# A change to a kernel

A Trainium2 kernel in raw Bass. Each change is traced through the code before it is run; then its result is given, and at the end why.

## The inputs

From the reference program:

~~~python
kernel_name = 'mk_decoder_preln_d1_seqx_r4_e3e38f'
~~~

The reference program's inputs, by name, type and shape:

~~~text
x: float32 [8, 112, 512]
ctx_2048: float32 [8, 375, 512]
L0_attn_Wq: float32 [512, 512]
L0_attn_Wkv: float32 [512, 256]
L0_attn_Wo: float32 [512, 512]
L0_attn_bo: float32 [512]
L0_xattn_q_w: float32 [512, 512]
L0_xattn_q_b: float32 [512]
L0_xattn_k_w: float32 [512, 512]
L0_xattn_k_b: float32 [512]
L0_xattn_v_w: float32 [512, 512]
L0_xattn_v_b: float32 [512]
L0_xattn_k_img_w: float32 [512, 512]
L0_xattn_k_img_b: float32 [512]
L0_xattn_v_img_w: float32 [512, 512]
L0_xattn_v_img_b: float32 [512]
L0_xattn_o_w: float32 [512, 512]
L0_xattn_o_b: float32 [512]
L0_xattn_norm_q_w: float32 [512]
L0_xattn_norm_k_w: float32 [512]
L0_xattn_norm_k_img_w: float32 [512]
L0_ffn_Wg: float32 [8, 512, 512]
L0_ffn_Wu: float32 [8, 512, 512]
L0_ffn_Wd: float32 [8, 512, 512]
L0_ffn_Wr: float32 [512, 8]
L0_ffn_temperature: float32 [1]
~~~

## The kernel

This version passes the check below. Parts that the changes do not touch are left out, as marked.

~~~python
from contextlib import ExitStack
import numpy as np
import concourse.bass as bass
from concourse import mybir
F32 = mybir.dt.float32
F32R = mybir.dt.float32r
ALU = mybir.AluOpType
ACT = mybir.ActivationFunctionType
AX = mybir.AxisListType
P = 128
B, S, D = 8, 112, 512
C = D // P
NH, HD = 16, 32
G = 4
R = NH // G
IMG, CTX = 257, 375
TXT = CTX - IMG
IMGP = IMG + 1
KEYS = IMGP + TXT
TILE = [P, P, KEYS - 2 * P]
CKEYS = 3 * P
TB = 4
TXTN = TB * TXT
HALF = B // 2 * S
E, F = 8, 512
FC = F // P
NT = B * S // P
NTOK = B * S
# ... lines 29 to 31 left out
WRP = 72
# ... lines 33 to 38 left out
def due(value):
    return not isinstance(value, int) or value > 0
class Count:
    def __init__(self):
        self.base, self.n = 0, 0
    def next(self):
        self.n += 1
        return self.base + self.n
    def enter(self, i, first, per):
        self.start, self.per = self.base + self.n, per
        self.base, self.n = self.start + (i - first) * per, 0
    def leave(self, rounds):
        assert self.n == self.per, (self.n, self.per)
        self.base, self.n = self.start + rounds * self.per, 0
def decoder(nc, x, ctxT, ctx_txt, ctx_last, wkv, wo_attn, bo8, wkT, wkiT, wvT, wviT, wqT, woT, ob, cols,
            wg, wu, wd, wr, out):
    with ExitStack() as ctx:
        base = 16640
        end = 229368
        def at(name, offset, shape, dt=F32):
            size = int(np.prod(shape[1:])) * 4
            assert base + offset + size <= end and offset % 32 == 0, (name, offset, size)
            return nc.alloc_sbuf_tensor_at(name, list(shape), dt, offset=base + offset)
        def pair(name, offset, shape):
            size = int(np.prod(shape[1:])) * 4
            return at(name + "_hi", offset, shape, F32R), at(name + "_lo", offset + size, shape, F32R)
        def sem(name):
            return ctx.enter_context(nc.semaphore(name))
        ident = at("ident", 0, [P, P])
        ones = at("ones", 512, [P, P])
        col = at("col", 1024, [P, NCOLS])
        wr_raw = at("wr_raw", 1184, [P, C, E])
# ... lines 71 to 73 left out
        mv = at("mv", 1728, [S, B, 2])
        lnx, lnr0, lna, rstd = (at(n, 1792 + 32 * i, [S, B]) for i, n in enumerate(("lnx", "lnr0", "lna", "rstd")))
        rm = at("rm", 1920, [S, B])
        meanT = at("meanT", 1952, [P, C, B])
        vT = at("vT", 2080, [P, B])
        vrep = at("vrep", 2112, [P, G, B])
# ... lines 80 to 86 stand in the diff
        wk_hi, wk_lo = pair("wk", VV0, [P, C, D])
        txt_raw = [at(f"txt_raw{t}", VV0 + 16384 + 7552 * t, [P, C, TXTN]) for t in range(2)]
        txt_hi, txt_lo = pair("txt", VV0 + 31488, [P, C, TXTN])
        A0 = QF0
        wki_hi, wki_lo = pair("wki", A0, [P, C, D])
        wv_hi, wv_lo = pair("wv", A0 + 16384, [P, C, D])
        wvi_hi, wvi_lo = pair("wvi", A0 + 32768, [P, C, D])
        woA = at("woA", A0 + 32768, [P, G, D])
        wvA = at("wvA", A0 + 40960, [P, C, P])
        rep = at("rep", A0 + 43008, [P, G, R, HD])
        o8 = at("o8", A0 + 45056, [B, D])
        CT0 = A0 + 49152
        ctx_hi, ctx_lo = zip(*(pair(f"ctx{i}", CT0 + 12288 * i, [P, C, CKEYS]) for i in range(2)))
        w_slot = [at(f"w_slot{i}", CT0 + 8192 * i, [P, C, D]) for i in range(2)]
        ctx_raw = [at(f"ctx_raw{i}", CT0 + 24576 + 6144 * i, [P, C, CKEYS]) for i in range(2)]
        wk_raw = at("wk_raw", CT0 + 24576, [P, C, D])
        KS0 = CT0 + 36864
        ksq, ksum, kx, kr0, ka = (at(n, KS0 + 1504 * i, [P, KEYS]) for i, n in enumerate(("ksq", "ksum", "kx", "kr0", "ka")))
        sel = at("sel", CT0 + 16384, [B, B, S])
        QF = at("QF", QF0, [P, C, NTOK])
        X1 = QF0 + 14336
        xt1_hi, xt1_lo = pair("xt1", X1, [P, C, NTOK])
        wq_hi, wq_lo = pair("wq", X1 + 28672, [P, C, D])
        qsq, qsum, qx, qr0, qa = (at(n, X1 + 45056 + 1792 * i, [P, HALF]) for i, n in enumerate(("qsq", "qsum", "qx", "qr0", "qa")))
# ... lines 111 to 146 stand in the diff
        d_txt = [sem(f"d_txt{t}") for t in range(2)]
        d_w = [sem(f"d_w{i}") for i in range(2)]
        d_ctx = [sem(f"d_ctx{i}") for i in range(2)]
        d_e = [sem(f"d_e{k}") for k in range(3)]
        const_ones = sem("const_ones")
        const_ident = sem("const_ident")
        const_sel = sem("const_sel")
        dve_own = sem("dve_own")
# ... lines 155 to 206 left out
        s_mm = sem("s_mm")
# ... lines 208 to 211 left out
        t_mm = sem("t_mm")
        pt_hi_done = sem("pt_hi_done")
        pt_lo_done = sem("pt_lo_done")
        vs_hi_done = sem("vs_hi_done")
        vs_lo_done = sem("vs_lo_done")
        pv_mm = sem("pv_mm")
        diag_done = sem("diag_done")
        wo_hi_done = sem("wo_hi_done")
        wo_lo_done = sem("wo_lo_done")
        ot_hi_done = sem("ot_hi_done")
        ot_lo_done = sem("ot_lo_done")
        o_mm = sem("o_mm")
        x2_done = sem("x2_done")
        ln2_x = sem("ln2_x")
        ln2_r = sem("ln2_r")
        ln2_done = sem("ln2_done")
        xn2_done = sem("xn2_done")
# ... lines 229 to 234 stand in the diff
        zt_done = sem("zt_done")
        zz_mm = sem("zz_mm")
        z_done = sem("z_done")
        r_act = sem("r_act")
        r_dve = sem("r_dve")
        e_hi_done = sem("e_hi_done")
        e_lo_done = sem("e_lo_done")
# ... lines 242 to 252 left out
        def mm3(pe, o, wh, wl, xh, xl, first, last):
            pe.matmul(o, wh, xh, start=first, stop=False)
            pe.matmul(o, wh, xl, start=False, stop=False)
            return pe.matmul(o, wl, xh, start=False, stop=last)
        def f(t):
            return t.bitcast(F32)
# ... lines 259 to 262 left out
        n_acc = 1 + sum(1 for i in range(1, NTOK) if i % S == 0 or i % P == 0)
        block = ctx.enter_context(nc.Block())
        @block.sync
        def _(sp):
            sp.dma_start(wk_raw[:], wkT).then_inc(d_wk, 16)
            sp.dma_start(txt_raw[0][:], ctx_txt[0]).then_inc(d_txt[0], 16)
            sp.dma_start(X[:], x.rearrange("b q d -> q b d")).then_inc(d_x, 16)
            sp.dma_start(col[:], cols).then_inc(d_small, 16)
            sp.dma_start(wr_raw[:], wr.rearrange("(c p) e -> p c e", p=P)).then_inc(d_wr, 16)
            sp.dma_start(txt_raw[1][:], ctx_txt[1]).then_inc(d_txt[1], 16)
            sp.dma_start(wvA[:], wkv.rearrange("(c p) n -> p c n", p=P)[:, :, P:2 * P]).then_inc(d_attn, 16)
            sp.dma_start(woA[:], wo_attn.rearrange("(g p) n -> p g n", p=P)).then_inc(d_attn, 16)
            sp.dma_start(o8[:], bo8).then_inc(d_attn, 16)
            sp.dma_start(w_slot[0][:], wkiT).then_inc(d_w[0], 16)
            sp.dma_start(w_slot[1][:], wvT).then_inc(d_w[1], 16)
            sp.wait_ge(w_lo_done, 1)
            sp.dma_start(w_slot[0][:], wviT).then_inc(d_w[0], 16)
            sp.wait_ge(wk_lo_done, 1)
            def load_ctx(b, i, par):
                if due(b - 1):
                    sp.wait_ge(ctx_lo_done, b - 1)
                sp.dma_start(ctx_raw[par][:], ctxT[ds(b, 1)].rearrange("a p c n -> (a p) c n")).then_inc(d_ctx[par], 16)
            load_ctx(0, 0, 0)
            load_ctx(1, 0, 1)
            pairs(sp, 1, B // 2, load_ctx)
            if due(B - 1):
                sp.wait_ge(ctx_lo_done, B - 1)
            sp.dma_start(ctx_raw[0][:, :, 0:P], ctx_last).then_inc(d_ctx[0], 16)
            sp.wait_ge(vl_mm, 1)
            sp.dma_start(wq_raw[:], wqT).then_inc(d_wq, 16)
            sp.dma_start(ob_sb[:], ob).then_inc(d_ob, 16)
            sp.wait_ge(vl_done, 1)
            sp.wait_ge(v_evac, 3 * B)
            for b in range(B):
# ... lines 297 to 318 stand in the diff
                    sp.wait_ge(acc_done, NT * (E - 1) + j + 1)
                sp.dma_start(out[j * P:(j + 1) * P, :], acc[:, j, :]).then_inc(d_out, 16)
            sp.wait_ge(d_out, 16 * NT)
        @block.tensor
        def _(pe):
            def ktxt(u):
# ... lines 325 to 327 left out
                if due(u - 3):
                    pe.wait_ge(k_evac, u - 3)
                for k in range(C):
                    mm = mm3(pe, ps[:, c, 0:TXTN], wk_hi[:, k, c * P:(c + 1) * P], wk_lo[:, k, c * P:(c + 1) * P],
                             txt_hi[:, k, :], txt_lo[:, k, :], k == 0, k == C - 1)
                mm.then_inc(ktxt_mm, 1)
# ... lines 334 to 345 left out
            for c in range(C):
                mm = pe.matmul(ps[:, 5, 0:B], wvA[:, c, :], meanT[:, c, :], start=(c == 0), stop=(c == C - 1))
# ... lines 348 to 350 left out
            for g in range(G):
                mm = pe.matmul(ps[:, 6, g * B:(g + 1) * B], rep[:, g, :, :].rearrange("p r d -> p (r d)"), vT[:, :],
# ... lines 353 to 356 left out
            for g in range(G):
                mm = pe.matmul(ps[0:B, 7, :], vrep[:, g, :], woA[:, g, :], start=(g == 0), stop=(g == G - 1))
# ... lines 359 to 371 left out
            def values(b, par, t, last=False):
# ... lines 373 to 375 left out
                for k in range(C):
                    mm = mm3(pe, ps[:, 4 + t, :], ctx_hi[par][:, k, t * P:(t + 1) * P],
                             ctx_lo[par][:, k, t * P:(t + 1) * P], wh[:, k, :], wl[:, k, :], k == 0, k == C - 1)
                mm.then_inc(vl_mm if last else v_mm, 1)
            def project(b, i, par, first=False):
                pe.wait_ge(ctx_lo_done, b + 1)
                for c in range(C):
                    pe.wait_ge(k_evac, 5 + 4 * b + c)
                    for k in range(C):
                        mm = mm3(pe, ps[:, c, 0:IMGP], wki_hi[:, k, c * P:(c + 1) * P], wki_lo[:, k, c * P:(c + 1) * P],
# ... lines 386 to 399 left out
            def transpose_x(b, src, bank, done, free, out_sem):
                pe.wait_ge(done, b + 1)
                if due(b - 1):
                    pe.wait_ge(free, b - 1)
                for c in range(C):
                    mm = pe.transpose(ps[:, bank, c * S:(c + 1) * S], src[b % 2][:, c * P:(c + 1) * P], ident[0:S, 0:S])
                mm.then_inc(out_sem, 1)
# ... lines 407 to 417 left out
            for u in range(2 * C):
# ... lines 419 to 422 left out
                for k in range(C):
                    mm = mm3(pe, ps[:, 2 + c, 0:HALF], wq_hi[:, k, c * P:(c + 1) * P], wq_lo[:, k, c * P:(c + 1) * P],
                             xt1_hi[:, k, h * HALF:(h + 1) * HALF], xt1_lo[:, k, h * HALF:(h + 1) * HALF],
                             k == 0, k == C - 1)
                mm.then_inc(q_mm, 1)
# ... lines 428 to 430 left out
            def scores(n, g, a):
                pe.wait_ge(sk_hi, 2 * n + 2)
                pe.wait_ge(sk_klo, n + 1)
                pe.wait_ge(sk_qlo, n + 1)
                if due(8 * (n - 1) + 4 * a + 4):
                    pe.wait_ge(exp_done, 8 * (n - 1) + 4 * a + 4)
                s = g % 2
                for i, (x_, k_) in enumerate(((qs_hi, ks_hi), (qs_hi, ks_lo), (qs_lo, ks_hi))):
                    for r in (2 * a, 2 * a + 1):
                        rows = slice(HD * r, HD * r + HD)
                        mm = pe.matmul(ps[0:S, r, 0:KEYS], x_[s][rows, :], k_[s][rows, :], start=(i == 0), stop=(i == 2))
                mm.then_inc(s_mm, 1)
            def turn(n, g, t):
                m = 3 * n + t
                pe.wait_ge(norm_done, 4 * n + 4)
                if due(m - 1):
                    pe.wait_ge(pt_lo_done, m - 1)
                k = TILE[t]
                for r in range(R):
                    mm = pe.transpose(ps[0:k, 4 + (g + t) % 2, r * S:(r + 1) * S], prob[g][:, r, t * P:t * P + k],
                                      ident[0:S, 0:S])
                mm.then_inc(t_mm, 1)
            def pv(n, g, t):
                m = 3 * n + t
                pe.wait_ge(vs_lo_done, n + 1)
# ... lines 456 to 503 stand in the diff
                if due(n - 1):
                    pe.wait_ge(hf_done, n - 1)
                for w, bank, done in ((eg, c % 2, gate_mm), (eu, 2 + c % 2, up_mm)):
                    for k in range(C):
                        mm = mm3(pe, ps[:, bank, 0:nt], w[par][0][:, k, c * P:(c + 1) * P], w[par][1][:, k, c * P:(c + 1) * P],
                                 xt_hi[:, k, t0:t0 + nt], xt_lo[:, k, t0:t0 + nt], k == 0, k == C - 1)
                    mm.then_inc(done, 1)
            def down(e, par, part):
                pe.wait_ge(h_lo_done, 8 * e + 4 * part + 4)
                for j in range(4 * part, (4, NT)[part]):
                    d = NT * e + j
                    if due(d - 1):
                        pe.wait_ge(acc_done, d - 1)
                    for k in range(FC):
                        mm = mm3(pe, ps[:, 4 + (par + j) % 2, :], h_hi[:, k, j * P:(j + 1) * P], h_lo[:, k, j * P:(j + 1) * P],
                                 ed[par][0][:, k, :], ed[par][1][:, k, :], k == 0, k == FC - 1)
                    mm.then_inc(down_mm, 1)
            def expert(e, i, par, last=False):
                for c in range(1, FC):
                    gate_up(e, par, 0, c)
                gate_up(e, par, 1, 0)
                pe.wait_ge(e_lo_done, 3 * e + 3)
                down(e, par, 0)
                for c in range(1, FC):
                    gate_up(e, par, 1, c)
                if not last:
                    pe.wait_ge(e_lo_done, 3 * e + 5)
# ... lines 531 to 551 stand in the diff
            down(0, 0, 0)
            for c in range(1, FC):
                gate_up(0, 0, 1, c)
            pe.wait_ge(e_lo_done, 5)
            gate_up(1, 1, 0, 0)
            down(0, 0, 1)
            expert(1, 0, 1)
            pairs(pe, 1, E // 2 - 1, expert)
            expert(E - 2, 0, 0)
            expert(E - 1, 0, 1, True)
        @block.scalar
        def _(act):
            own = Count()
            act.preload_act_table_set("natural_log_exp_and_others")
            def hi(o, i):
                return act.activation(o, i, ACT.Copy)
# ... lines 568 to 572 left out
            hi(wk_hi[:], wk_raw[:]).then_inc(wk_hi_done, 1)
            act.wait_ge(d_txt[0], 16)
            hi(txt_hi[:], txt_raw[0][:]).then_inc(txt_hi_done, 1)
# ... lines 576 to 658 left out
            def stage_kq(b, g):
                n = 4 * b + g
                if due(2 * n - 2):
                    act.wait_ge(s_mm, 2 * n - 2)
                act.activation(ks_hi[g % 2][:, :], KT[:, g, ds(b, 1), :].rearrange("p a n -> p (a n)"),
                               ACT.Copy).then_inc(sk_hi, 1)
                act.activation(qs_hi[g % 2][:, :], QF[:, g, ds(b * S, S)], ACT.Copy).then_inc(sk_hi, 1)
            def stage_v(b, g):
                n = 4 * b + g
                if due(3 * n - 3):
                    act.wait_ge(pv_mm, 3 * n - 3)
                act.activation(vs_hi[g % 2][:, :, :],
                               VV[:, ds(b, 1), :, g * P:(g + 1) * P].rearrange("p a t n -> p (a t) n"),
                               ACT.Copy).then_inc(vs_hi_done, 1)
            def exps(n, g, a):
                act.wait_ge(max_done, 4 * n + 2 * a + 2)
                if due(3 * n - 9):
                    act.wait_ge(t_mm, 3 * n - 9)
                for r in (2 * a, 2 * a + 1):
                    for kind, (k0, k1) in enumerate(((0, IMG), (IMGP, KEYS))):
                        act.activation(prob[g][:, r, k0:k1], ps[0:S, r, k0:k1], ACT.Exp, bias=nmax[:, g, r, kind:kind + 1],
                                       accum_out=psums[:, g, r, kind:kind + 1]).then_inc(exp_done, 1)
# ... lines 681 to 702 stand in the diff
            stage_kq(0, 1)
# ... lines 704 to 733 stand in the diff
                    act.wait_ge(x2t_mm, c + 1)
                    hi(xt_hi[:, :, c * S:(c + 1) * S], ps[:, 4 + c % 2, 0:C * S].rearrange("p (c n) -> p c n", c=C))\
                        .then_inc(xt_hi_done, 1)
                if b + 2 < B:
                    split_o(b + 2)
                if b <= B:
                    c = b - 1
                    act.wait_ge(ln2_x, b)
                    root(lnr0[:, c:b], lnx[:, c:b]).then_inc(ln2_r, 1)
                    act.wait_ge(ln2_done, b)
                    if due(c - 1):
# ... lines 745 to 760 stand in the diff
            act.activation(zone[:], dist[:], ACT.Exp, scale=-1.0 / 0.1).then_inc(r_act, 1)
            act.activation(fb[:], dist[:], ACT.Exp, scale=-1.0 / 0.3).then_inc(r_act, 1)
            def unit(n, nt):
                act.wait_ge(gate_mm, n + 1)
                if due(n - 1):
                    act.wait_ge(hf_done, n - 1)
                return nt
            def gate_up(e, part, c, first=False):
                n = 8 * e + 4 * part + c
                t0, nt = PART[part]
                unit(n, nt)
                act.activation(silu[c % 2][:, 0:nt], ps[:, c % 2, 0:nt], ACT.Silu).then_inc(silu_done, 1)
                act.wait_ge(hf_done, n + 1)
                if due(NT * e - 3 if part == 0 else NT * e):
                    act.wait_ge(down_mm, NT * e - 3 if part == 0 else NT * e)
                hi(h_hi[:, c, t0:t0 + nt], hf[c % 2][:, 0:nt]).then_inc(h_hi_done, 1)
            def expert(e, i, par, last=False):
                for c in range(1, FC):
                    gate_up(e, 0, c)
                    if not last:
                        if due(NT * e):
                            act.wait_ge(down_mm, NT * e)
# ... lines 783 to 787 left out
            act.wait_ge(d_acc, 16 * n_acc)
            act.wait_ge(xt_lo_done, B)
# ... lines 790 to 796 left out
        def _(dve):
            own = Count()
            def lo(o, i, hi_):
                return dve.tensor_tensor(o, i, f(hi_), ALU.subtract)
# ... lines 801 to 903 left out
            for b in range(B + 1):
# ... lines 905 to 909 left out
                if b >= 1:
                    c = b - 1
                    dve.wait_ge(xt1_hi_done, c + 1)
                    lo(xt1_lo[:, :, c * S:(c + 1) * S], ps[:, c % 2, 0:C * S].rearrange("p (c n) -> p c n", c=C), xt1_hi[:, :, c * S:(c + 1) * S]).then_inc(xt1_lo_done, 1)
            for h in range(2):
# ... lines 915 to 917 left out
                dve.tensor_scalar(qx[:], ps[:, 6 + h, 0:HALF], 1.0 / D, RMS_EPS, ALU.mult, ALU.add).then_inc(qx_done, 1)
# ... lines 919 to 924 left out
            def q_lo(b, g):
                n = 4 * b + g
                dve.wait_ge(sk_hi, 2 * n + 2)
                lo(qs_lo[g % 2][:, :], QF[:, g, ds(b * S, S)], qs_hi[g % 2][:, :]).then_inc(sk_qlo, 1)
            def v_lo(b, g):
                n = 4 * b + g
                dve.wait_ge(vs_hi_done, n + 1)
                lo(vs_lo[g % 2][:, :, :], VV[:, ds(b, 1), :, g * P:(g + 1) * P].rearrange("p a t n -> p (a t) n"), vs_hi[g % 2][:, :, :]).then_inc(vs_lo_done, 1)
            def maxima(n, g, a):
                dve.wait_ge(s_mm, 2 * n + a + 1)
                for kind, (k0, k1) in enumerate(((0, IMG), (IMGP, KEYS))):
                    dve.tensor_reduce(nmax[:, g, 2 * a:2 * a + 2, kind], ps[0:S, 2 * a:2 * a + 2, k0:k1], AX.X, ALU.max,
                                      negate=True).then_inc(max_done, 1)
            def reciprocals(n, g, a):
                dve.wait_ge(exp_done, 8 * n + 4 * a + 4)
                dve.reciprocal(prec[:, g, 2 * a:2 * a + 2, :], psums[:, g, 2 * a:2 * a + 2, :]).then_inc(rec_done, 1)
# ... lines 941 to 947 stand in the diff
                for r in range(R):
# ... lines 949 to 976 stand in the diff
            for a in range(2):
# ... lines 978 to 991 stand in the diff
                    dve.wait_ge(o_mm, b)
                    dve.tensor_tensor(X[:, c, :], ps[0:S, c % 4, :], X[:, c, :], ALU.add).then_inc(x2_done, 1)
                    dve.wait_ge(x2_done, b)
                    ln_sums([c])
                    dve.tensor_scalar(lnx[:, c:b], mv[:, c, 1:2], LN_EPS, None, ALU.add).then_inc(ln2_x, 1)
                if b >= 3:
                    t = b - 3
# ... lines 999 to 1017 stand in the diff
            dve.wait_ge(zz_mm, 1)
            dve.tensor_scalar(z[:].rearrange("p t e -> p (t e)"), ps[:, 6, 0:NT * E], itemp, None, ALU.mult).then_inc(r_dve, 1)
            dve.wait_ge(r_act, 1)
            dve.tensor_scalar(inh[:], inh[:], 1.0, None, ALU.add).then_inc(dve_own, 1)
            dve.wait_ge(dve_own, own.next())
            dve.reciprocal(inh[:], inh[:]).then_inc(dve_own, 1)
            dve.wait_ge(dve_own, own.next())
            dve.tensor_scalar(dist[:], inh[:], -ZONE_MID, None, ALU.add).then_inc(dve_own, 1)
            dve.wait_ge(dve_own, own.next())
            dve.tensor_scalar(rnk[:], dist[:], -1.0, None, ALU.mult).then_inc(dve_own, 1)
            dve.wait_ge(dve_own, own.next())
            dve.tensor_tensor(dist[:], dist[:], rnk[:], ALU.max).then_inc(r_dve, 1)
            dve.wait_ge(r_dve, 2)
            dve.tensor_scalar(rnk[:], inh[:], ZONE_LO, None, ALU.is_ge).then_inc(dve_own, 1)
            dve.wait_ge(dve_own, own.next())
            dve.scalar_tensor_tensor(rnk[:], inh[:], ZONE_HI, rnk[:], ALU.is_le, ALU.mult).then_inc(dve_own, 1)
            dve.wait_ge(dve_own, own.next())
            dve.wait_ge(r_act, 3)
            dve.tensor_tensor(wtok[:], zone[:], rnk[:], ALU.mult).then_inc(dve_own, 1)
            dve.wait_ge(dve_own, own.next())
            dve.tensor_reduce(s1[:], wtok[:], AX.X, ALU.add).then_inc(dve_own, 1)
            dve.wait_ge(dve_own, own.next())
            dve.tensor_scalar(s1[:], s1[:], 1e-8, None, ALU.is_lt).then_inc(dve_own, 1)
# ... lines 1041 to 1043 left out
            dve.tensor_tensor(rank2[:], fb_j, fb_e, ALU.is_gt).then_inc(dve_own, 1)
            dve.wait_ge(dve_own, own.next())
            dve.tensor_reduce(rnk[:], rank2[:], AX.X, ALU.add).then_inc(dve_own, 1)
# ... lines 1047 to 1077 left out
            def gate_up(e, part, c):
                n = 8 * e + 4 * part + c
                t0, nt = PART[part]
                dve.wait_ge(silu_done, n + 1)
                dve.wait_ge(up_mm, n + 1)
                if due(n - 1):
                    dve.wait_ge(h_hi_done, n - 1)
                if due(n - 1):
                    dve.wait_ge(h_lo_done, n - 1)
                dve.tensor_tensor(hf[c % 2][:, 0:nt], silu[c % 2][:, 0:nt], ps[:, 2 + c % 2, 0:nt], ALU.mult)\
                   .then_inc(hf_done, 1)
                dve.wait_ge(h_hi_done, n + 1)
                lo(h_lo[:, c, t0:t0 + nt], hf[c % 2][:, 0:nt], h_hi[:, c, t0:t0 + nt]).then_inc(h_lo_done, 1)
# ... lines 1091 to 1116 left out
        def _(pool):
# ... lines 1118 to 1178 left out
            for i in range(4):
                ins = pool.memset(prob[i][:, :, IMG:IMGP], 0.0)
            ins.then_inc(pool_own, 1)
            pool.wait_ge(pool_own, own.next())
            def k_lo(b, g):
                n = 4 * b + g
                pool.wait_ge(sk_hi, 2 * n + 1)
                pool.tensor_tensor(ks_lo[g % 2][:, :], KT[:, g, ds(b, 1), :].rearrange("p a n -> p (a n)"),
                                   f(ks_hi[g % 2][:, :]), ALU.subtract).then_inc(sk_klo, 1)
            def normalise(n, g, a):
                pool.wait_ge(rec_done, 2 * n + a + 1)
                for kind, (k0, k1) in enumerate(((0, IMG), (IMGP, KEYS))):
# ... lines 1191 to 1226 stand in the diff
         "cols", "wg", "wu", "wd", "wr")
def lay_out(i):
    c = np.asarray(i["ctx_2048"])
    t = c.transpose(0, 2, 1).reshape(B, C, P, CTX).transpose(0, 2, 1, 3)
    ctxT = np.zeros((B, P, C, CKEYS), c.dtype)
    ctxT[..., :IMG] = t[..., :IMG]
    ctxT[..., IMGP:KEYS] = t[..., IMG:]
# ... lines 1234 to 1236 left out
    def wT(w):
        return np.asarray(w).T.reshape(C, P, D).transpose(1, 0, 2)
# ... lines 1239 to 1260 left out
~~~

## The check

Each version is built for the chip and then run in the instruction-level simulator with its race detector on. The run must end, and the outputs must be finite and agree with the reference within bounds. A version can fail by a data race, a semaphore race, a deadlock, NaN or inf, wrong values, a read of memory that it has not written, or a refusal by the build. The simulator fills memory that was never written with NaN and refuses most reads of bytes that still belong to an earlier tile. The race detector takes semaphore waits and drains, with what follows from them, as order. Queue order serves between TensorE's matmuls and transposes, except in the row-tile case below; on another engine it does not order a compute instruction's write after an earlier compute instruction's read, whatever the distance. It also counts as data races, when nothing orders them, two engines on one PSUM bank and 32-partition quadrant, reads included; two matmuls from different row tiles of one tiling mode into one bank and quadrant; and two Pool instructions in which different Q7 cores both read or both write the same 16 partitions, the cores being counted from each operand's start partition. A wait on an engine's compute instruction covers its earlier compute instructions. Most reads of SBUF or PSUM bytes last written under another tensor's name are refused, padding included.

## Change 1, to the kernel above

~~~diff
--- before.py
+++ after.py
@@ -80,7 +80,6 @@
         mcorr = at("mcorr", 2240, [P, B])
         vlast = at("vlast", 2496, [B, D])
         tril = at("tril", 5120, [P, E, E])
-        zT = at("zT", 1536, [E, NTOK])
         KT0, VV0, QF0 = 5376, 5376 + 48128, 5376 + 48128 + 49152
         KT = at("KT", KT0, [P, C, B, KEYS])
         VV = at("VV", VV0, [P, B, 3, D])
@@ -111,36 +110,35 @@
         xn1 = [at(f"xn1_{i}", X1 + 54016 + 2048 * i, [S, D]) for i in range(2)]
         wq_raw = at("wq_raw", X1 + 58112, [P, C, D])
         ob_sb = at("ob_sb", X1 + 66304, [S, D])
-        prob = [at(f"prob{i}", X1 + 6016 * i, [S, R, KEYS]) for i in range(4)]
-        a1 = X1 + 24064
-        pt_hi, pt_lo = zip(*(pair(f"pt{i}", a1 + 3584 * i, [P, R * S]) for i in range(2)))
-        ks_hi, ks_lo = zip(*(pair(f"ks{i}", a1 + 7168 + 3008 * i, [P, KEYS]) for i in range(2)))
-        vs_hi, vs_lo = zip(*(pair(f"vs{i}", a1 + 13184 + 3072 * i, [P, 3, P]) for i in range(2)))
-        qs_hi, qs_lo = zip(*(pair(f"qs{i}", a1 + 19328 + 896 * i, [P, S]) for i in range(2)))
-        nmax, psums, prec = (at(n, a1 + 21120 + 128 * i, [S, G, R, 2]) for i, n in enumerate(("nmax", "psums", "prec")))
-        wo_hi, wo_lo = pair("wo", a1 + 21504, [P, C, D])
-        wo_raw = at("wo_raw", a1 + 37888, [P, C, D])
-        ot_hi, ot_lo = zip(*(pair(f"ot{i}", X1 + o, [P, C, S]) for i, o in enumerate((33792, 37376, 40960, 61952))))
-        nmr = at("nmr", a1 + 50176, [S, B])
-        xn2 = [at(f"xn2_{i}", a1 + 46080 + 2048 * i, [S, D]) for i in range(2)]
-        X0 = end - base - 16384
-        X = at("X", X0 // 32 * 32, [S, B, D])
-        w0 = KT0
-        xt_hi, xt_lo = pair("xt", w0 + 49152, [P, C, NTOK])
-        acc = at("acc", w0 + 77824, [P, NT, D])
-        h_hi, h_lo = pair("h", w0 + 92160, [P, FC, NTOK])
-        e_raw = [at(f"e_raw{i}", w0 + 120832 + 8192 * i, [P, C, D]) for i in range(3)]
-        eg, eu, ed = ([pair(f"{n}{i}", w0 + (0, 145408)[i] + 16384 * k, [P, C, D]) for i in range(2)]
-                      for k, n in enumerate(("eg", "eu", "ed")))
-        M0 = w0 + 194560
-        silu = [at(f"silu{i}", M0 + 2048 * i, [P, 4 * P]) for i in range(2)]
-        hf = [at(f"hf{i}", M0 + 4096 + 2048 * i, [P, 4 * P]) for i in range(2)]
-        r0 = M0 + 8192
+        pt_hi, pt_lo = zip(*(pair(f"pt{i}", X1 + 3584 * i, [P, R * S]) for i in range(3)))
+        qs_hi, qs_lo = zip(*(pair(f"qs{i}", X1 + 10752 + 896 * i, [P, S]) for i in range(2)))
+        nmax, psums, prec = (at(n, X1 + 12544 + 128 * i, [S, G, R, 2]) for i, n in enumerate(("nmax", "psums", "prec")))
+        nmr = at("nmr", X1 + 12928, [S, B])
+        wo_raw = at("wo_raw", QF0 + 28672, [P, C, D])
+        prob = [at(f"prob{i}", QF0 + 36864 + 6016 * i, [S, R, KEYS]) for i in range(4)]
+        wo_hi, wo_lo = pair("wo", QF0 + 60928, [P, C, D])
+        ks_hi, ks_lo = zip(*(pair(f"ks{i}", QF0 + 77312 + 3008 * i, [P, KEYS]) for i in range(2)))
+        vs_hi, vs_lo = zip(*(pair(f"vs{i}", QF0 + 83328 + 3072 * i, [P, 3, P]) for i in range(2)))
+        xn2 = [at(f"xn2_{i}", QF0 + 89472 + 2048 * i, [S, D]) for i in range(2)]
+        X0 = (end - base - 16384) // 32 * 32
+        X = at("X", X0, [S, B, D])
+        ot_hi, ot_lo = zip(*(pair(f"ot{i}", VV0 + 16384 + 3584 * i, [P, C, S]) for i in range(4)))
+        r0 = QF0 + 77312
+        zT = at("zT", X1, [E, NTOK])
         wr_hi, wr_lo = pair("wr", r0, [P, C, WRP])
-        rank2 = at("rank2", r0, [P, NT, E, E])
-        (z, inh, dist, zone, fb, rnk, wtok) = (at(n, r0 + 2304 + 224 * i, [P, NT, E])
-                                               for i, n in enumerate(("z", "inh", "dist", "zone", "fb", "rnk", "wtok")))
-        s1, s2 = (at(n, r0 + 3872 + 32 * i, [P, NT]) for i, n in enumerate(("s1", "s2")))
+        rank2 = at("rank2", r0 + 2304, [P, NT, E, E])
+        z, inh, dist, zone, fb, rnk = (at(n, r0 + 4096 + 224 * i, [P, NT, E])
+                                       for i, n in enumerate(("z", "inh", "dist", "zone", "fb", "rnk")))
+        s1, s2 = (at(n, r0 + 5440 + 32 * i, [P, NT]) for i, n in enumerate(("s1", "s2")))
+        xt_hi, xt_lo = pair("xt", KT0, [P, C, NTOK])
+        acc = at("acc", KT0 + 28672, [P, NT, D])
+        silu = [at(f"silu{i}", KT0 + 43008 + 2048 * i, [P, 4 * P]) for i in range(2)]
+        wtok = at("wtok", KT0 + 47104, [P, NT, E])
+        h_hi, h_lo = pair("h", QF0, [P, FC, NTOK])
+        e_raw = [at(f"e_raw{i}", QF0 + 28672 + 8192 * i, [P, C, D]) for i in range(3)]
+        eu, ed, eg = ([pair(f"{n}{i}", (VV0, QF0 + 53248)[i] + 16384 * k, [P, C, D]) for i in range(2)]
+                      for k, n in enumerate(("eu", "ed", "eg")))
+        hf = [at(f"hf{i}", QF0 + 102400 + 2048 * i, [P, 4 * P]) for i in range(2)]
         ps = ctx.enter_context(nc.psum_tensor("ps", [P, 8, 512], F32))
         (d_wk, d_x, d_small, d_attn, d_wq, d_ob, d_wo, d_acc, d_wr, d_out, d_vl) = (
             sem(n) for n in ("d_wk", "d_x", "d_small", "d_attn", "d_wq", "d_ob", "d_wo", "d_acc", "d_wr", "d_out", "d_vl"))
@@ -229,6 +227,7 @@
         x2t_mm = sem("x2t_mm")
         xt_hi_done = sem("xt_hi_done")
         xt_lo_done = sem("xt_lo_done")
+        wr_zero = sem("wr_zero")
         wr_hi_done = sem("wr_hi_done")
         wr_lo_done = sem("wr_lo_done")
         z_mm = sem("z_mm")
@@ -297,22 +296,25 @@
                 sp.dma_start(VV[0:1, b, 2, :], vlast[b:b + 1, :]).then_inc(d_vl, 16)
             sp.wait_ge(q_fin, 8)
             sp.dma_start(wo_raw[:], woT).then_inc(d_wo, 16)
-            sp.wait_ge(pv_mm, 3 * B * G)
+            sp.wait_ge(wo_lo_done, 1)
             def load_e(e, i, par):
                 for k, w in enumerate((wg, wu, wd)):
                     if due(3 * e + k - 2):
                         sp.wait_ge(e_lo_done, 3 * e + k - 2)
+                    if isinstance(e, int) and 3 * e + k == 1:
+                        sp.wait_ge(t_mm, 3 * B * G)
                     sp.dma_start(e_raw[k][:], w[ds(e, 1)].rearrange("a (c p) n -> p (a c) n", p=P)).then_inc(d_e[k], 16)
             load_e(0, 0, 0)
-            load_e(1, 0, 1)
-            sp.wait_ge(x2_done, B)
             flat = 0
             while flat < NTOK:
                 b, s = divmod(flat, S)
                 t, p = divmod(flat, P)
                 n = min(S - s, P - p)
+                if s == 0:
+                    sp.wait_ge(x2_done, b + 1)
                 sp.dma_start(acc[p:p + n, t, :], X[s:s + n, b, :]).then_inc(d_acc, 16)
                 flat += n
+            load_e(1, 0, 1)
             pairs(sp, 1, E // 2, load_e)
             for j in range(NT):
                 if due(NT * (E - 1) + j + 1):
@@ -456,48 +458,63 @@
                 pe.wait_ge(pt_lo_done, m + 1)
                 if due(4 * (n - 1)):
                     pe.wait_ge(diag_done, 4 * (n - 1))
-                k, v, p, o = TILE[t], g % 2, (g + t) % 2, ps[:, 6 + g % 2, 0:R * S]
+                k, v, p, o = TILE[t], g % 2, t, ps[:, 6 + g % 2, 0:R * S]
                 mm = mm3(pe, o, vs_hi[v][0:k, t, :], vs_lo[v][0:k, t, :], pt_hi[p][0:k, :], pt_lo[p][0:k, :],
                          t == 0, t == 2)
                 mm.then_inc(pv_mm, 1)
-            def attend(b, ahead=2):
+            def project_out(b):
+                pe.wait_ge(ot_lo_done, b + 1)
+                if due(b - 3):
+                    pe.wait_ge(x2_done, b - 3)
+                for k in range(C):
+                    mm = mm3(pe, ps[0:S, b % 4, :], ot_hi[b % 4][:, k, :], ot_lo[b % 4][:, k, :],
+                             wo_hi[:, k, :], wo_lo[:, k, :], k == 0, k == C - 1)
+                mm.then_inc(o_mm, 1)
+            def attend(b, first=False, last=False):
                 for g in range(G):
-                    n, more = 4 * b + g, g + 2 < G or ahead
-                    n2, g2 = n + 2, (g + 2) % G
-                    turn(n, g, 0)
-                    turn(n, g, 1)
-                    if more:
-                        scores(n2, g2, 0)
-                    pv(n, g, 0)
-                    turn(n, g, 2)
-                    pv(n, g, 1)
-                    if more:
-                        scores(n2, g2, 1)
-                    pv(n, g, 2)
+                    n = 4 * b + g
+                    for t in range(3):
+                        turn(n, g, t)
+                        if t < 2 and not (last and g + 2 >= G):
+                            scores(n + 2, (g + 2) % G, t)
+                        if not (first and 3 * g + t < 2):
+                            back = (t - 2) // 3
+                            pv(n + back, (g + back) % G, (t - 2) % 3)
             pe.wait_ge(q_evac, 8)
             pe.wait_ge(xt1_lo_done, B)
             for n in range(2):
                 for a in range(2):
                     scores(n, n, a)
             pe.wait_ge(qx_done, 2)
-            attend(0)
+            attend(0, first=True)
             with pe.Fori(1, B - 1) as b:
                 attend(b)
-            attend(B - 1, 0)
+            attend(B - 1, last=True)
             pe.wait_ge(wo_lo_done, 1)
             pe.wait_ge(exp_done, 8 * B * G)
-            pe.wait_ge(diag_done, 4 * B * G)
-            for b in range(B + 2):
+            project_out(0)
+            pv(B * G - 1, G - 1, 1)
+            project_out(1)
+            pv(B * G - 1, G - 1, 2)
+            def logits(h):
+                pe.wait_ge(wr_lo_done, 1)
+                pe.wait_ge(xt_lo_done, B // 2 * (h + 1))
+                pe.wait_ge(diag_done, 4 * B * G)
+                for k in range(C):
+                    mm = mm3(pe, ps[0:WRP, 6 + h, 0:HALF], wr_hi[:, k, :], wr_lo[:, k, :],
+                             xt_hi[:, k, h * HALF:(h + 1) * HALF], xt_lo[:, k, h * HALF:(h + 1) * HALF], k == 0, k == C - 1)
+                mm.then_inc(z_mm, 1)
+            for b in range(2, B + 2):
                 if b < B:
-                    pe.wait_ge(ot_lo_done, b + 1)
-                    if due(b - 3):
-                        pe.wait_ge(x2_done, b - 3)
-                    for k in range(C):
-                        mm = mm3(pe, ps[0:S, b % 4, :], ot_hi[b % 4][:, k, :], ot_lo[b % 4][:, k, :],
-                                 wo_hi[:, k, :], wo_lo[:, k, :], k == 0, k == C - 1)
-                    mm.then_inc(o_mm, 1)
-                if b >= 2:
-                    transpose_x(b - 2, xn2, 4 + b % 2, xn2_done, xt_lo_done, x2t_mm)
+                    project_out(b)
+                if b == B:
+                    logits(0)
+                transpose_x(b - 2, xn2, 4 + b % 2, xn2_done, xt_lo_done, x2t_mm)
+            logits(1)
+            pe.wait_ge(zt_done, 2)
+            for j in range(NT):
+                mm = pe.transpose(ps[:, 6, j * E:(j + 1) * E], zT[:, j * P:(j + 1) * P], ident[0:E, 0:E])
+            mm.then_inc(zz_mm, 1)
             def gate_up(e, par, part, c):
                 n = 8 * e + 4 * part + c
                 t0, nt = PART[part]
@@ -531,21 +548,9 @@
                     gate_up(e + 1, 1 - par, 0, 0)
                 down(e, par, 1)
             pe.wait_ge(xt_lo_done, B)
+            pe.wait_ge(x2_done, B)
             pe.wait_ge(e_lo_done, 2)
-            gate_up(0, 0, 0, 0)
-            pe.wait_ge(wr_lo_done, 1)
-            pe.wait_ge(diag_done, 4 * B * G)
-            for h in range(2):
-                for k in range(C):
-                    mm = mm3(pe, ps[0:WRP, 6 + h, 0:HALF], wr_hi[:, k, :], wr_lo[:, k, :],
-                             xt_hi[:, k, h * HALF:(h + 1) * HALF], xt_lo[:, k, h * HALF:(h + 1) * HALF], k == 0, k == C - 1)
-                mm.then_inc(z_mm, 1)
-            gate_up(0, 0, 0, 1)
-            pe.wait_ge(zt_done, 2)
-            for j in range(NT):
-                mm = pe.transpose(ps[:, 6, j * E:(j + 1) * E], zT[:, j * P:(j + 1) * P], ident[0:E, 0:E])
-            mm.then_inc(zz_mm, 1)
-            for c in range(2, FC):
+            for c in range(FC):
                 gate_up(0, 0, 0, c)
             gate_up(0, 0, 1, 0)
             pe.wait_ge(e_lo_done, 3)
@@ -681,22 +686,33 @@
             def pt_hi_part(n, g, t):
                 m, k = 3 * n + t, TILE[t]
                 act.wait_ge(t_mm, m + 1)
-                if due(m - 1):
-                    act.wait_ge(pv_mm, m - 1)
-                hi(pt_hi[(g + t) % 2][0:k, :], ps[0:k, 4 + (g + t) % 2, 0:R * S]).then_inc(pt_hi_done, 1)
-            def attend(b, left=3):
+                if due(m - 2):
+                    act.wait_ge(pv_mm, m - 2)
+                hi(pt_hi[t][0:k, :], ps[0:k, 4 + (g + t) % 2, 0:R * S]).then_inc(pt_hi_done, 1)
+            def split_o(b):
+                if due(b - 3):
+                    act.wait_ge(o_mm, b - 3)
+                hi(ot_hi[b % 4][:, :, :], QF[:, :, b * S:(b + 1) * S]).then_inc(ot_hi_done, 1)
+            def attend(b, last=False):
                 for g in range(G):
                     n = 4 * b + g
                     pt_hi_part(n, g, 0)
+                    if not last or g + 1 < G:
+                        exps(n + 1, (g + 1) % G, 1)
+                    else:
+                        split_o(1)
                     pt_hi_part(n, g, 1)
-                    if g + 3 < G or left:
+                    if not last or g + 3 < G:
                         stage_kq(b + (g + 3) // G, (g + 3) % G)
-                    if g + 1 < G or left:
+                    if last and g == G - 1:
+                        split_o(2)
+                    pt_hi_part(n, g, 2)
+                    if not last or g + 2 < G:
+                        exps(n + 2, (g + 2) % G, 0)
+                    elif g == 2:
+                        split_o(0)
+                    if not last or g + 1 < G:
                         stage_v(b + (g + 1) // G, (g + 1) % G)
-                    pt_hi_part(n, g, 2)
-                    if g + 2 < G or left:
-                        for a in range(2):
-                            exps(n + 2, (g + 2) % G, a)
             act.wait_ge(k_fin, 8 * B)
             act.wait_ge(q_fin, 8)
             stage_kq(0, 0)
@@ -704,30 +720,20 @@
             act.wait_ge(d_vl, 16 * B)
             stage_v(0, 0)
             act.wait_ge(qx_done, 2)
-            for n in range(2):
-                for a in range(2):
-                    exps(n, n, a)
+            for n, a in ((0, 0), (0, 1), (1, 0)):
+                exps(n, n, a)
             stage_kq(0, 2)
             act.wait_ge(d_wo, 16)
             hi(wo_hi[:], wo_raw[:]).then_inc(wo_hi_done, 1)
             attend(0)
             with act.Fori(1, B - 1) as b:
                 attend(b)
-            attend(B - 1, 0)
+            attend(B - 1, last=True)
             def split_e(e, par, k, count):
                 if due(count):
                     act.wait_ge(d_e[k], count)
                 w = (eg, eu, ed)[k]
                 act.activation(w[par][0][:], e_raw[k][:], ACT.Copy).then_inc(e_hi_done, 1)
-            def split_o(b):
-                if due(b - 3):
-                    act.wait_ge(o_mm, b - 3)
-                hi(ot_hi[b % 4][:, :, :], QF[:, :, b * S:(b + 1) * S]).then_inc(ot_hi_done, 1)
-            act.wait_ge(pv_mm, 3 * B * G)
-            act.wait_ge(diag_done, 4 * B * G)
-            act.wait_ge(wo_lo_done, 1)
-            for b in range(3):
-                split_o(b)
             for b in range(1, B + 3):
                 if b >= 3:
                     c = b - 3
@@ -745,16 +751,17 @@
                         act.wait_ge(x2t_mm, c - 1)
                     act.activation(xn2[c % 2][:], X[:, c, :], ACT.Identity, bias=nmr[:, c:b],
                                    scale=rstd[:, c:b]).then_inc(xn2_done, 1)
-                if b in (4, 6, 8):
-                    split_e(0, 0, b // 2 - 2, 16)
-            act.wait_ge(d_wr, 16)
-            act.wait_ge(wr_hi_done, 1)
-            act.wait_ge(xt_lo_done, B)
-            act.wait_ge(d_acc, 16 * n_acc)
-            hi(wr_hi[:, :, 0:E], wr_raw[:, :, :]).then_inc(wr_hi_done, 1)
-            for h in range(2):
-                act.wait_ge(z_mm, h + 1)
-                act.activation(zT[:, h * HALF:(h + 1) * HALF], ps[0:E, 6 + h, 0:HALF], ACT.Copy).then_inc(zt_done, 1)
+                if b in (2, 4, 8):
+                    split_e(0, 0, (2, 4, 8).index(b), 16)
+                if b == 6:
+                    act.wait_ge(wr_zero, 1)
+                    act.wait_ge(d_wr, 16)
+                    hi(wr_hi[:, :, 0:E], wr_raw[:, :, :]).then_inc(wr_hi_done, 1)
+                if b == B:
+                    act.wait_ge(z_mm, 1)
+                    act.activation(zT[:, 0:HALF], ps[0:E, 6, 0:HALF], ACT.Copy).then_inc(zt_done, 1)
+            act.wait_ge(z_mm, 2)
+            act.activation(zT[:, HALF:NTOK], ps[0:E, 7, 0:HALF], ACT.Copy).then_inc(zt_done, 1)
             act.wait_ge(r_dve, 1)
             act.activation(inh[:], z[:], ACT.Exp, scale=-1.0).then_inc(r_act, 1)
             act.wait_ge(r_dve, 2)
@@ -941,7 +948,7 @@
             def pt_lo_part(n, g, t):
                 m, k, s = 3 * n + t, TILE[t], (g + t) % 2
                 dve.wait_ge(pt_hi_done, m + 1)
-                lo(pt_lo[s][0:k, :], ps[0:k, 4 + s, 0:R * S], pt_hi[s][0:k, :]).then_inc(pt_lo_done, 1)
+                lo(pt_lo[t][0:k, :], ps[0:k, 4 + s, 0:R * S], pt_hi[t][0:k, :]).then_inc(pt_lo_done, 1)
             def diagonal(b, g):
                 n = 4 * b + g
                 dve.wait_ge(pv_mm, 3 * n + 3)
@@ -949,28 +956,27 @@
                     rows = slice(HD * r, HD * r + HD)
                     dve.tensor_scalar(QF[rows, g, ds(b * S, S)], ps[rows, 6 + g % 2, r * S:(r + 1) * S], vbsum[rows, g:g + 1],
                                       None, ALU.add).then_inc(diag_done, 1)
-            def attend(b, left=3):
+            def attend(b, first=False, last=False):
                 for g in range(G):
                     n = 4 * b + g
                     pt_lo_part(n, g, 0)
+                    if not last or g + 1 < G:
+                        reciprocals(n + 1, (g + 1) % G, 0)
+                    v_lo(b, g)
+                    if not (first and g < 2):
+                        diagonal(b - (g < 2), (g - 2) % G)
                     pt_lo_part(n, g, 1)
-                    if g + 1 < G or left:
+                    if not last or g + 1 < G:
                         reciprocals(n + 1, (g + 1) % G, 1)
-                    if g + 2 < G or left:
+                    if not last or g + 2 < G:
                         maxima(n + 2, (g + 2) % G, 0)
                     pt_lo_part(n, g, 2)
-                    if g + 1 < G or left:
-                        v_lo(b + (g + 1) // G, (g + 1) % G)
-                    if g + 3 < G or left:
+                    if not last or g + 2 < G:
+                        maxima(n + 2, (g + 2) % G, 1)
+                    if not last or g + 3 < G:
                         q_lo(b + (g + 3) // G, (g + 3) % G)
-                    if g + 2 < G or left:
-                        maxima(n + 2, (g + 2) % G, 1)
-                    diagonal(b, g)
-                    if g + 2 < G or left:
-                        reciprocals(n + 2, (g + 2) % G, 0)
             q_lo(0, 0)
             q_lo(0, 1)
-            v_lo(0, 0)
             dve.wait_ge(q_fin, 8)
             for a in range(2):
                 maxima(0, 0, a)
@@ -978,14 +984,19 @@
                 maxima(1, 1, a)
             reciprocals(0, 0, 0)
             reciprocals(0, 0, 1)
-            reciprocals(1, 1, 0)
             q_lo(0, 2)
             dve.wait_ge(wo_hi_done, 1)
             lo(wo_lo[:], wo_raw[:], wo_hi[:]).then_inc(wo_lo_done, 1)
-            attend(0)
+            attend(0, first=True)
             with dve.Fori(1, B - 1) as b:
                 attend(b)
-            attend(B - 1, 0)
+            attend(B - 1, last=True)
+            diagonal(B - 1, 2)
+            dve.wait_ge(s_mm, 2 * B * G)
+            dve.memset(f(wr_hi[:]), 0.0).then_inc(dve_own, 1)
+            dve.wait_ge(dve_own, own.next())
+            dve.memset(f(wr_lo[:]), 0.0).then_inc(wr_zero, 1)
+            diagonal(B - 1, 3)
             for b in range(1, B + 3):
                 c = b - 1
                 if b <= B:
@@ -999,19 +1010,16 @@
                     dve.wait_ge(xt_hi_done, t + 1)
                     lo(xt_lo[:, :, t * S:(t + 1) * S], ps[:, 4 + t % 2, 0:C * S].rearrange("p (c n) -> p c n", c=C),
                        xt_hi[:, :, t * S:(t + 1) * S]).then_inc(xt_lo_done, 1)
+                if b == B - 1:
+                    dve.wait_ge(wr_hi_done, 1)
+                    dve.wait_ge(wr_zero, 1)
+                    lo(wr_lo[:, :, 0:E], wr_raw[:, :, :], wr_hi[:, :, 0:E]).then_inc(wr_lo_done, 1)
                 if b <= B:
                     dve.wait_ge(ln2_r, b)
                     refine(rstd[:, c:b], lnr0[:, c:b], lna[:, c:b], lnx[:, c:b]).then_inc(dve_own, 1)
                     dve.wait_ge(dve_own, own.next())
                     dve.scalar_tensor_tensor(nmr[:, c:b], mv[:, c, 0:1], -1.0, rstd[:, c:b], ALU.mult, ALU.mult)\
                        .then_inc(ln2_done, 1)
-            dve.wait_ge(d_acc, 16 * n_acc)
-            dve.wait_ge(xn2_done, B)
-            dve.memset(f(wr_hi[:]), 0.0).then_inc(dve_own, 1)
-            dve.wait_ge(dve_own, own.next())
-            dve.memset(f(wr_lo[:]), 0.0).then_inc(wr_hi_done, 1)
-            dve.wait_ge(wr_hi_done, 2)
-            dve.tensor_tensor(wr_lo[:, :, 0:E], wr_raw[:, :, :], f(wr_hi[:, :, 0:E]), ALU.subtract).then_inc(wr_lo_done, 1)
             itemp = s2[:, 0:1]
             dve.reciprocal(itemp, col[:, TEMP:TEMP + 1]).then_inc(dve_own, 1)
             dve.wait_ge(dve_own, own.next())
@@ -1191,36 +1199,40 @@
                     p = prob[g][:, 2 * a:2 * a + 2, k0:k1]
                     pool.tensor_tensor(p, p, prec[:, g, 2 * a:2 * a + 2, kind:kind + 1].to_broadcast([S, 2, k1 - k0]), ALU.mult)\
                         .then_inc(norm_done, 1)
-            def attend(b, left=3):
+            def attend(b, last=False):
                 for g in range(G):
                     n = 4 * b + g
-                    if g + 1 < G or left:
+                    if not last or g + 1 < G:
+                        normalise(n + 1, (g + 1) % G, 0)
                         normalise(n + 1, (g + 1) % G, 1)
-                    if g + 3 < G or left:
+                    if not last or g + 3 < G:
                         k_lo(b + (g + 3) // G, (g + 3) % G)
-                    if g + 2 < G or left:
-                        normalise(n + 2, (g + 2) % G, 0)
             k_lo(0, 0)
             k_lo(0, 1)
             normalise(0, 0, 0)
             normalise(0, 0, 1)
-            normalise(1, 1, 0)
             k_lo(0, 2)
             attend(0)
             with pool.Fori(1, B - 1) as b:
                 attend(b)
-            attend(B - 1, 0)
+            attend(B - 1, last=True)
             def o_lo(b):
                 pool.wait_ge(ot_hi_done, b + 1)
                 pool.tensor_tensor(ot_lo[b % 4][:, :, :], QF[:, :, b * S:(b + 1) * S], f(ot_hi[b % 4][:, :, :]), ALU.subtract)\
                     .then_inc(ot_lo_done, 1)
             def e_lo(e, par):
-                for k, w in enumerate((eg, eu, ed)):
-                    pool.wait_ge(e_hi_done, 3 * e + k + 1)
-                    pool.tensor_tensor(w[par][1][:], e_raw[k][:], f(w[par][0][:]), ALU.subtract).then_inc(e_lo_done, 1)
+                for k in range(3):
+                    e_lo_part(e, par, k)
+            def e_lo_part(e, par, k):
+                w = (eg, eu, ed)[k]
+                pool.wait_ge(e_hi_done, 3 * e + k + 1)
+                pool.tensor_tensor(w[par][1][:], e_raw[k][:], f(w[par][0][:]), ALU.subtract).then_inc(e_lo_done, 1)
             for b in range(B):
                 o_lo(b)
-            e_lo(0, 0)
+                if b == 5:
+                    e_lo_part(0, 0, 0)
+            e_lo_part(0, 0, 1)
+            e_lo_part(0, 0, 2)
             e_lo(1, 1)
             pairs(pool, 1, E // 2, lambda e, i, par: e_lo(e, par))
 NAMES = ("x", "ctxT", "ctx_txt", "ctx_last", "wkv", "wo_attn", "bo8", "wkT", "wkiT", "wvT", "wviT", "wqT", "woT", "ob",
~~~

### Trace

1. The hunks, in diff order.
 - Layout: `zT` moves to X1, and pt becomes 3 slots. `prob`, `wo`, `ks`, `vs`, `xn2`, `ot`, the router tiles, `xt`, `acc`, `h`, `e_raw`, `eu/ed/eg` and `hf` all move.
 - Semaphore `wr_zero` is new.
 - SP: `load_e(0)` starts after `wo_lo_done`, with a `t_mm` wait before k=1. The acc copies wait per batch on `x2_done`, and `load_e(1)` follows them.
 - PE: pv lags turn by two (banks 6/7). `project_out` (banks 0-3) and `logits` (6/7) are interleaved, and zz goes ahead of gate_up.
 - ACT: pt_hi is indexed by t, exps are split, and split_o runs inside the last attend. wr_hi enters the LN2 loop, where the first two split_e calls move to earlier trips.
 - DVE: pt_lo, diagonal and reciprocals are re-placed, and the wr memsets move earlier.
 - Pool: normalise order changes, and e_lo is split in parts.

2. Space. QF0=102656 and X1=QF0+14336. pt ends at X1+10752, qs at 12544, the statistics at 12928, nmr at 12960, which is QF0+27296. `wo_raw` is 28672..36864, prob ..60928, wo ..77312, ks ..83328, vs ..89472, xn2 ..93568 (relative to QF0). X0=196320 is QF0+93664, so xn2 clears it. X ends at 212704, under end-base=212728. Offsets are multiples of 32.

3. Are first writes of the attention tiles ordered after the projection phase? ACT waits `k_fin` 8*B and `q_fin` 8 before `stage_kq`, and the wo_raw load waits `q_fin`. ks now covers part of `ob_sb`. The old wo_raw DMA covered `ob_sb` under the same `q_fin` wait, so that wait orders its reader, and ACT has it as well. The wait before Pool's prob memset is in left-out lines. The new place covers wq, the tail of xt1_lo and part of qsq, all inputs to the q work that ends in q_fin.

4. Do the three pt slots hold? Entry m=3n+t uses slot t. ACT waits `pv_mm` m-2, which covers pv entry m-3, the former user. PE issues turn(m), then pv(m-2). At m=3, pv_mm>=1 needs pv 0, issued after turn 2. At m=95, >=93 needs pv 92, issued after turn 94. Transpose bank (g+t)%2 equals m parity, and `pt_lo_done` m-1 frees it. This neither races nor cycles.

5. vs slots: stage_v(n+1) waits `pv_mm` 3n, so pv(n-1,2), issued in turn n at t=1, is done. v_lo(n) comes after pt_lo(n,0), and pv(n,0) comes at t=2. For diagonals, pv(n,0) needs `diag_done` 4(n-1), that is through n-2. DVE runs diagonal n-2 in turn n, waiting `pv_mm` 3n-3, whose pv was issued in turn n-1. First trips: n=0,1 are skipped. At the end, diagonals 30 and 31 follow attend, making 128 increments.

6. Scores against exps: scores(n+2,0) needs exps(n+1,0), issued by ACT in turn n-1. scores(n+2,1) needs exps(n+1,1), issued after pt_hi(n,0). maxima(n+1,1) came in DVE turn n-1. exps(n+2,0) after pt_hi(n,2) needs maxima(n+2,0) after pt_lo(n,1). At start ACT has exps 0/0, 0/1, 1/0, then 1/1 inside turn 0, and counts remain in order. stage_kq(n+3) needs `s_mm` 2n+4, the scores of n+1, which are already issued. Pool's normalise(n+1) gets both `rec_done` values in turn n. No circle appears.

7. split_o has lost its `pv_mm` and `diag_done` waits. Can it read QF too early? split_o(0..2) run during b=7 and read batches 0..2. PE's pv waited on those diagonals before the t_mm values that ACT has seen. split_o(7) is in ACT trip b=5, after `ln2_done` 4, whose DVE instruction follows every diagonal. Closed.

8. ot lies at VV0+16384..30720, inside VV batches 2 to 4. Those were last read by stage_v and v_lo, long before b=7, and pv ordering carries it. ed[0] covers the ot slots. ACT writes it at b==8 after `ln2_x` 8, which follows DVE's `o_mm` 8, so all projections are done. eg[0] at b==2 covers VV batches 5..7, and `ln2_done` 2 follows v_lo(7,3).

9. Does the tail deadlock? project_out(0) and (1) need ot 0 and 1. ACT does these after pt_hi(30,2) and pt_hi(31,0), independent of pv(31,1..2). logits(0) at PE b=8 needs `wr_lo_done` from DVE b=7, which needs wr_hi from ACT b=6, which needs `x2t_mm` 4 from PE b=5. ACT b=8 waits `x2t_mm` 6 and 6, both from PE b=7, then `z_mm` 1, issued before PE's transpose 6. SP issues e_raw[0] before its t_mm wait, so ACT b=2 is served. Pool's eg part after o_lo(5) waits for an e_hi_done made at ACT b=2, before split_o(5) at b=3. It terminates.

10. Router tiles: wr covers ks[0], and DVE waits `s_mm` 64 before its memset. ACT fills columns 0:E after `wr_zero`, and the padding is read under the wr name. rank2 and the rest cover ks bytes that are finished. zT covers pt[0]; its write follows `z_mm` 1, after all pv in the PE queue. zz waits `zt_done` 2, and bank 6 was read out by then.

11. Expert tiles: e_raw[1] covers prob, and `t_mm` 96 closes it. e_raw[0] equals wo_raw, closed by `wo_lo_done`. acc, at KT0+28672..43008, is written after x2_done, which follows every score and k_lo. `x2_done` B on PE protects banks 0-3 before gate_up.

12. hf and eg[1] cover X while the acc copies read it, and DVE's `d_acc` wait was removed. ACT's `act.wait_ge(d_acc, 16 * n_acc)` remains ahead of its expert work. DVE's hf write waits `silu_done`, so it is ordered after the copies. ed[1]_lo covers z through s2. Pool waits for the e_hi of expert 1. The exact split calls stand in left-out lines, but the visible loop puts them after a gate_up that waited `hf_done`, after DVE's router section. wtok, needed later, sits apart at KT0+47104, and silu ends exactly there. h covers QF and zT, which are consumed by then.

13. Names and operands: slices stay within tiles, PSUM readers are ACT and DVE only, and Pool operands all start at partition 0. `(t - 2) // 3` gives -1, -1, 0 with parts 1, 2, 0, as intended.

14. Weighing: no step left a fault. The riskiest access is the hf write over X, closed by ACT's `d_acc` wait through `silu_done`. What remains is the left-out waits before the prob memset and around the expert-1 splits. A pass is forecast.

Verdict before the run: it passes the check (chance of passing: 77 in 100).

### Result

The version passed the check.

## Why change 1 passed

A near version failed with a data race:

~~~text
RaceCondition: Single-core race (core 0)
WRITE(zT_68) without proper synchronization with prior op READ(rstd_60) which is Activation instruction #611, but this WRITE is only synchronized with Activation instructions through #610.
Prior Instruction I-4943 : ACT Activation wait:S[x2t_mm]>=6 out=[dt.float32@xn2_1_146_set:[[512, 112], [1, 512]]] in=[dt.float32@X_147_set+3584:[[4096, 112], [1, 512]], dt.float32@nmr_129_set+7:[[8, 112], [1, 1]], dt.float32@rstd_60_set+7:[[8, 112], [1, 1]], 0] func=ActivationFunctionType.Identity  update:S[xn2_done]++1
[cut]
~~~

From that version to this one:

~~~diff
--- before.py
+++ after.py
@@ -81,5 +81,4 @@
         vlast = at("vlast", 2496, [B, D])
         tril = at("tril", 5120, [P, E, E])
-        zT = at("zT", 1536, [E, NTOK])
         KT0, VV0, QF0 = 5376, 5376 + 48128, 5376 + 48128 + 49152
         KT = at("KT", KT0, [P, C, B, KEYS])
@@ -126,4 +125,5 @@
         ot_hi, ot_lo = zip(*(pair(f"ot{i}", VV0 + 16384 + 3584 * i, [P, C, S]) for i in range(4)))
         r0 = QF0 + 77312
+        zT = at("zT", X1, [E, NTOK])
         wr_hi, wr_lo = pair("wr", r0, [P, C, WRP])
         rank2 = at("rank2", r0 + 2304, [P, NT, E, E])
~~~

The easiest place to break is the early write of `zT` inside ACT's LN2 loop. At `b == B` its own wait is `z_mm` 1, which comes from `logits(0)`; of the LN2 batches that needs just `xt_lo_done` 4, besides `wr_lo_done` and `diag_done`.

In the near version `zT` sits at offset 1536 and ends at 1536+3584=5120. That range includes `rstd` at 1888. Before the write, the same trip reads `scale=rstd[:, c:b]` for column 7. The message names exactly this pair: the write is ordered after ACT instructions only through #610, while the read is #611. ACT queue order does not order a write after an earlier read; that rule is the checker's, as stated for the check.

In the first kernel the same address was safe: `act.wait_ge(xt_lo_done, B)` stood before the copies, and the chain through `x2t_mm` and `xn2_done` put every `rstd` read earlier.

`zT = at("zT", X1, [E, NTOK])` moves it onto pt[0], also 3584 bytes. `z_mm` 1 follows all `pv` matmuls in the PE queue, and each `pv` waited `pt_lo_done`, so pt[0]'s readers are finished. Later `h_lo`, which starts at X1, covers `zT`, but DVE waits for `zz_mm` 1, after the zz transposes, long before it writes `h_lo`.

On a chip. No chip run of this version is shown, and a pass in the simulator leaves that open.

The trace in hindsight. The forecast was right. Step 10 decided it: `zT` covers pt[0], and its write follows `z_mm` 1 after every pv. It did not compare this with the old address, where `rstd` was live.

Step 3 is false in "ks now covers part of `ob_sb`": ks spans X1+62976 to X1+68992, and `ob_sb` spans X1+66304 to X1+68352, so ks covers all of it.

Step 3's doubt over the prob memset and step 12's over the expert-1 splits rested on left-out lines; the pass settles both for the simulator only.

To carry over. When a copy is moved earlier in a loop and its wait now covers only part of the batches, list every tile under its destination bytes and check that the remaining wait reaches the last read of each, reads on the same ScalarE queue included.
